# A change to a kernel

A Trainium2 kernel in raw Bass. Each change is traced through the code before it is run; then its result is given, and at the end why.

## The inputs

From the reference program:

~~~python
kernel_name = 'mk_macaron_d2_jaxref_r8_4f1001'
~~~

The reference program's inputs, by name, type and shape:

~~~text
L0_attn_hidden_states: float32 [4, 1024, 256]
L0_attn_Wq: float32 [2048, 256]
L0_attn_bq: float32 [2048]
L0_attn_Wk: float32 [512, 256]
L0_attn_bk: float32 [512]
L0_attn_Wv: float32 [512, 256]
L0_attn_bv: float32 [512]
L0_attn_Wo: float32 [256, 2048]
L0_ffn_weight: float32 [256, 256]
L0_ffn_bias: float32 [256]
L1_attn_w_qkv: float32 [256, 6144]
L1_attn_w_out: float32 [2048, 256]
L1_ffn_Wr: float32 [256, 1]
L1_ffn_br: float32 [1]
L1_ffn_W1: float32 [256, 1024]
L1_ffn_b1: float32 [1024]
L1_ffn_W2: float32 [1024, 256]
L1_ffn_b2: float32 [256]
~~~

## The kernel

This version passes the check below. Parts that the changes do not touch are left out, as marked.

~~~python
import concourse.bass as bass
from concourse import mybir
from contextlib import ExitStack
F32 = mybir.dt.float32
F32R = mybir.dt.float32r
BF16 = mybir.dt.bfloat16
ALU = mybir.AluOpType
ACT = mybir.ActivationFunctionType
AX = mybir.AxisListType
P = 128
B, S, D = 4, 1024, 256
KT = D // P
TB = S // P
NT = B * TB
H, HD = 16, 128
KVH = 4
GQ = H // KVH
CH = 512
# ... lines 19 to 23 left out
MAGIC = 1.5 * 2.0 ** 23
QMAX = 127.0
DFF = 4 * D
FT = DFF // P
TOPK = S // 8
def split3(nc, out, ah, al, bh, bl, start, stop):
    nc.tensor.matmul(out, al, bh, start=start, stop=False)
    nc.tensor.matmul(out, ah, bh, start=False, stop=False)
    return nc.tensor.matmul(out, ah, bl, start=False, stop=stop)
FIRST, MID, LAST, TAIL, AHEAD = "first", "mid", "last", "tail", "ahead"
class Shared:
    def __init__(self, nc, ctx):
        def sb(name, shape, dt):
            return ctx.enter_context(nc.sbuf_tensor(name, shape, dt))
        self.x = sb("x_resident", [P, NT, D], F32)
        self.ident = sb("ident", [P, P], F32)
# ... lines 40 to 45 left out
        self.stats = sb("ln_stats", [P, LNT, 6], F32)
# ... lines 47 to 49 left out
        self.rstd = sb("ln_rstd", [P, LNT], F32)
        self.nc = nc
        self.sems = []
    def sem(self, name):
        self.sems.append(self.nc.alloc_semaphore(name=name))
        return self.sems[-1]
# ... lines 56 to 59 left out
def setup_phase(nc, sh, x_in, w_in, bias_in):
    with ExitStack() as ctx:
        def sb(name, shape, dt):
            return ctx.enter_context(nc.sbuf_tensor(name, shape, dt))
# ... lines 64 to 70 left out
        ps_s = ctx.enter_context(nc.psum_tensor("ps_s", [P, D], F32))
# ... lines 72 to 122 left out
def aggregate(nc, dve, sh, s_mv, g, n=TB, lo=0):
    hi = lo + n
    mean_e, m2_e, mean_o, m2_o = (sh.stats[:, lo:hi, i] for i in (1, 2, 4, 5))
    nc.vector.tensor_tensor(sh.agg[:, 0, lo:hi], mean_e, mean_o, ALU.subtract).then_inc(s_mv, 1)
    nc.vector.tensor_tensor(sh.agg[:, 1, lo:hi], mean_e, mean_o, ALU.add).then_inc(s_mv, 1)
    nc.vector.tensor_tensor(sh.agg[:, 2, lo:hi], m2_e, m2_o, ALU.add)
    dve.wait_ge(s_mv, 5 * g + 2)
    nc.vector.scalar_tensor_tensor(sh.agg[:, 3, lo:hi], sh.agg[:, 0, lo:hi], 0.25, sh.agg[:, 0, lo:hi],
                                   ALU.mult, ALU.mult).then_inc(s_mv, 1)
    nc.vector.tensor_scalar(sh.mean[:, lo:hi], sh.agg[:, 1, lo:hi], 0.5, None, ALU.mult).then_inc(s_mv, 1)
    dve.wait_ge(s_mv, 5 * g + 3)
    nc.vector.scalar_tensor_tensor(sh.var[:, lo:hi], sh.agg[:, 2, lo:hi], 1.0 / D, sh.agg[:, 3, lo:hi],
                                   ALU.mult, ALU.add).then_inc(s_mv, 1)
def layernorm_tile(nc, sh, out, x_tile, j):
    return nc.vector.tensor_scalar(out, x_tile, sh.mean[:, j:j + 1], sh.rstd[:, j:j + 1], ALU.subtract, ALU.mult)
def x_tile(sh, t):
    return sh.x[:, bass.ds(t, 1), :].rearrange("p a d -> p (a d)")
def quant_ffn_phase(nc, sh, tag, batches):
    G = TB
    with ExitStack() as ctx:
        def sb(name, shape, dt):
            return ctx.enter_context(nc.sbuf_tensor(f"{tag}_{name}", shape, dt))
        xn = sb("xn", [P, G, D], F32)
        amax = sb("amax", [P, G], F32)
        scale = sb("scale", [P, 2, G], F32)
# ... lines 148 to 195 left out
        def _(pool):
            def rstd(g):
# ... lines 198 to 205 left out
            def add(g):
# ... lines 207 to 221 left out
        def _(act):
            def convert(g, first):
# ... lines 224 to 227 left out
                for j in range(G + 1):
                    if j < G:
                        nc.scalar.activation(qm[:, j, :], xn[:, j, :], ACT.Copy, scale=rec[:, j:j + 1],
                                             bias=MAGIC).then_inc(s_qm, 1)
# ... lines 232 to 265 left out
class Ln:
    def __init__(self, sh, tag):
        self.stats, self.mv, self.eps, self.rstd = (sh.sem(f"{tag}_{n}") for n in ("stats", "mv", "eps", "rstd"))
def ln_rstd(nc, pool, sh, ln, g, n=TB, lo=0):
    at = slice(lo, lo + n)
    pool.wait_ge(ln.mv, 5 * g + 5)
    nc.gpsimd.tensor_tensor(sh.rstd[:, at], sh.var[:, at], sh.eps[:, 0:n], ALU.add).then_inc(ln.eps, 1)
    pool.wait_ge(ln.eps, g + 1)
    nc.gpsimd.tensor_tensor(sh.rstd[:, at], sh.rstd[:, at], sh.mhalf[:, 0:n], ALU.pow).then_inc(ln.rstd, 1)
SC = float(HD) ** -0.5
# ... lines 276 to 278 left out
ROUTED_JOBS = {10: ("R", 0), 11: ("R", 1), 30: ("G", 0), 31: ("T", 0), 32: ("T", 1), 33: ("M1", 0), 34: ("M1", 1),
               35: ("M1", 2), 36: ("M1", 3), 37: ("HX", 0), 39: ("HX", 1), 41: ("M2", 0), 43: ("M2", 1), 45: ("M2", 2),
               47: ("M2", 3), 50: ("SC", 0), 51: ("SC", 1), 52: ("SC", 2), 53: ("SC", 3)}
QUANT_JOBS = {10: ("QT", 0), 12: ("QT", 1), 13: ("QP", 0), 14: ("QP", 1), 15: ("QP", 2), 16: ("QP", 3)}
TURN_JOBS = {5: ("X", 0), 6: ("X", 1), 7: ("X", 2), 8: ("X", 3)}
STEPS = {"QA": (QUANT_JOBS, 18), "QB": (QUANT_JOBS, 18), "FA": (ROUTED_JOBS, 55), "FB": (ROUTED_JOBS, 55), "X": (TURN_JOBS, 10)}
QUANT, ROUTED = ("QA", "QB"), ("FA", "FB")
# ... lines 286 to 291 stand in the diff
        self.rows, self.banks = rows, banks
        self.at, self.first, self.last = {}, {}, {}
        t = begin
        for kind, b, earliest in chain:
            t = max(t, earliest)
# ... lines 297 to 310 left out
        self.no = {}
# ... lines 312 to 314 left out
        self.place, self.claim, self.high, self.by_dve, self.by_act, self.taker = {}, {}, {}, {}, {}, []
# ... lines 316 to 324 left out
        self.at[t] = kind, b, s
        self.first.setdefault((kind, b), t)
        self.last[kind, b] = t
# ... lines 328 to 333 left out
        name, part = STEPS[kind][0][s]
# ... lines 335 to 346 left out
class Chain:
# ... lines 348 to 360 left out
        self.b1 = sb("b1", [P, FT], F32)
        self.b2 = sb("b2", [P, D], F32)
        self.wr = sb("wr", [P, D], F32)
        self.br = sb("br", [P, 1], F32)
        self.cols = sb("cols", [P, 2], F32)
        self.iota = sb("iota", [P, P], F32)
        self.before = sb("before", [P, P], F32)
        self.logit = sb("logit", [P, TB], F32)
        self.peak = sb("peak", [P, 1], F32)
        self.higher = sb("higher", [P, 3, TB], F32)
        self.part_rank = sb("part_rank", [P, TB], F32)
        self.rank = sb("rank", [P, TB], F32)
        self.sel = sb("sel", [P, TB], F32)
        self.ex = sb("ex", [P, TB], F32)
        self.weight = sb("weight", [P, TB], F32)
        self.zsum = sb("zsum", [P, 2], F32)
        self.amax = sb("amax", [P, TB], F32)
        self.scale = sb("scale", [P, TB], F32)
        self.rec = sb("rec", [P, TB], F32)
        self.zero, self.one = self.cols[:, 0:1], self.cols[:, 1:2]
        self.tiles = r1[:].rearrange("p (t d) -> p t d", t=TB)
        self.xs = r1[:, 0:2 * PAIR].rearrange("p (a d) -> p a d", a=2)
        self.gh, self.gl = (r1r[:, i * S:(i + 1) * S].rearrange("p (f t) -> p f t", f=FT) for i in range(2))
        self.row, self.hid = r2[:], r2[:]
        self.hot = r2[:].rearrange("p (t d) -> p t d", t=TB)
        self.qb = r2[:].bitcast(BF16).rearrange("p (t d) -> p t d", t=TB)
        self.hotT = r3r[:].rearrange("p (t d) -> p t d", t=TB)
        self.junk = r3[:].bitcast(BF16)
        self.qT = r3[:].bitcast(BF16).rearrange("p (t k d) -> p t k d", t=TB, k=KT)
        self.half = r4[:].rearrange("p (t d) -> p t d", t=2)
        self.fh, self.fl = (r4r[:, i * D:(i + 1) * D].rearrange("p (k t) -> p k t", k=KT) for i in range(2))
        self.g = r4[:].rearrange("p (f t) -> p f t", f=4)
        self.ofh, self.ofl = (r4r[:, i * D:(i + 1) * D] for i in range(2))
    def begin(self, sh, tag, plan, ps_job, tile):
        def sem(name):
            return sh.sem(f"{tag}_{name}")
        self.plan, self.ps_job, self.tile, self.own_emptied = plan, ps_job, tile, {}
        self.ln = Ln(sh, tag)
        self.made, self.high, self.taken, self.took = (sem(n) for n in ("made", "high", "taken", "took"))
        self.xs_set, self.w_hi, self.w_lo = sem("xs"), sem("w_hi"), sem("w_lo")
        self.q_xn, self.q_amax, self.q_sc, self.q_rec, self.q_qm, self.q_qb, self.q_bias, self.q_add = (
            sem(f"q_{n}") for n in ("xn", "amax", "scale", "rec", "qm", "qb", "bias", "add"))
        self.f_xn, self.f_dot, self.f_l, self.f_half, self.f_add, self.f_nm, self.f_e, self.f_cmp = (
            sem(f"f_{n}") for n in ("xn", "dot", "l", "half", "add", "nm", "e", "cmp"))
        self.f_part, self.f_rank, self.f_hot, self.f_sel, self.f_es, self.f_zs, self.f_zi, self.f_wt = (
            sem(f"f_{n}") for n in ("part", "rank", "hot", "sel", "es", "zs", "zi", "wt"))
        self.f_g, self.f_gh, self.f_gl, self.f_oh = (sem(f"f_{n}") for n in ("g", "gh", "gl", "oh"))
        self.f_ol = sem("f_ol")
# ... lines 409 to 417 left out
    def x(self, b, j):
        return self.sh_x[:, self.tile(b) + j, :]
# ... lines 420 to 437 left out
        for part, steps in ((W1, W1_STEPS), (W2, W2_STEPS)):
# ... lines 439 to 442 left out
def mlp_source(a, part, v):
    if part == W1:
        m, k = v % 8 // 2, v % 2
        return a["mlp_w1"][:, k * DFF + m * D:k * DFF + (m + 1) * D]
    return a["mlp_w2"][:, v % 8 * D:(v % 8 + 1) * D]
def split_mlp(nc, pool, c, part, v, src):
    hi, lo = weight_unit(c, part, v)
# ... lines 450 to 491 left out
        at = c.group(b, 2 * i, 2 * i + 2)
        nc.gpsimd.tensor_tensor(at, c.half, at, ALU.add).then_inc(c.f_add, 1)
def act_evict(nc, act, c, t):
    if not c.plan.job(t - 1):
        return
    kind, v, part = c.plan.job(t - 1)
    if kind in ("QP", "M2", "SC"):
        return
    act.wait_ge(c.made, c.plan.made(kind, v, part))
    src = c.bank(kind, v, part)
    if kind == "QT":
        nc.scalar.activation(c.qT[:, 4 * part:4 * part + 4].rearrange("p t k d -> p (t k d)"), src[:].bitcast(BF16),
                             ACT.Copy).then_inc(c.took, 1)
    elif kind == "X":
        nc.scalar.activation(c.xh[:, v % 2, :, PAIR // 2 * part:PAIR // 2 * (part + 1)],
                             src[:].rearrange("p (k t) -> p k t", k=KT), ACT.Copy).then_inc(c.high, 1)
    elif kind == "R":
        nc.scalar.activation(c.row[:, part * CH:(part + 1) * CH], src[:], ACT.Copy).then_inc(c.took, 1)
    elif kind == "G":
        act.wait_ge(c.f_add, 4 * v + 4)
        nc.scalar.activation(c.fh, src[:, 0:D].rearrange("p (k t) -> p k t", k=KT), ACT.Copy).then_inc(c.high, 1)
    elif kind == "T":
        nc.scalar.activation(c.hotT[:, 4 * part:4 * part + 4, :].rearrange("p t d -> p (t d)"), src[:],
                             ACT.Copy).then_inc(c.took, 1)
    elif kind == "M1":
        nc.scalar.activation(c.hid[:, part * D:(part + 1) * D], src[:, 0:D], ACT.Copy).then_inc(c.took, 1)
    else:
        if part:
            act.wait_ge(c.f_gl, 2 * v + 1)
        for j in range(4):
            last = nc.scalar.activation(c.g[:, j, :], src[:, j * P:(j + 1) * P], ACT.Gelu,
                                        bias=c.b1[:, 4 * part + j:4 * part + j + 1])
            last.then_inc(c.f_g if j < 3 else c.took, 1)
        act.wait_ge(c.f_g, 6 * v + 3 * part + 3)
        act.wait_ge(c.took, c.plan.by_act["HX", v, part])
        nc.scalar.activation(c.gh[:, 4 * part:4 * part + 4, :], c.g, ACT.Copy).then_inc(c.f_gh, 1)
def act_background(nc, act, c, t):
    if t not in c.plan.at:
        return
    kind, b, s = c.plan.at[t]
    n = c.plan.no[kind, b]
    if kind in QUANT:
        if s in (8, 10):
            if s == 8:
                act.wait_ge(c.q_rec, n + 1)
            for j in range(s // 2 * 4 - 16, s // 2 * 4 - 12):
                nc.scalar.activation(c.tiles[:, j, :], c.tiles[:, j, :], ACT.Copy, scale=c.rec[:, j:j + 1],
                                     bias=MAGIC).then_inc(c.q_qm, 1)
        if s in (9, 11):
            lo = 4 * (s == 11)
            act.wait_ge(c.q_qm, TB * n + lo + 4)
            nc.scalar.activation(c.qb[:, lo:lo + 4, :], c.tiles[:, lo:lo + 4, :], ACT.Copy, bias=-MAGIC).then_inc(c.q_qb, 1)
    if kind in ROUTED:
        if s in HALVES:
            i = HALVES.index(s)
            act.wait_ge(c.f_xn, TB * n + 2 * i + 2)
            if i:
                act.wait_ge(c.f_add, 4 * n + i)
            nc.scalar.activation(c.half, c.tiles[:, 2 * i:2 * i + 2, :], ACT.Copy, scale=0.5).then_inc(c.f_half, 1)
        if s == 14:
            act.wait_ge(c.f_nm, n + 1)
            nc.scalar.activation(c.ex[:], c.logit[:], ACT.Exp, bias=c.peak[:, 0:1]).then_inc(c.f_e, 1)
        if s == 49:
            act.wait_ge(c.taken, c.plan.by_dve["M2", n, 3])
            nc.scalar.activation(c.ofh, c.o[:], ACT.Copy).then_inc(c.f_oh, 1)
def dve_evict(nc, dve, sh, c, t):
    if not c.plan.job(t - 1):
        return
    kind, v, part = c.plan.job(t - 1)
    b = c.plan.at[t - 1][1]
    if kind in ACT_TAKES:
        return
    src = c.bank(kind, v, part)
    if kind in ("X", "G"):
        dve.wait_ge(c.high, c.plan.high[kind, v, part])
    else:
        dve.wait_ge(c.made, c.plan.made(kind, v, part))
    if kind == "QP":
        if part:
            dve.wait_ge(c.q_add, 4 * v + part)
        for i in range(2):
            last = nc.vector.scalar_tensor_tensor(c.half[:, i, :], src[:, i * D:(i + 1) * D],
                                                  c.scale[:, 2 * part + i:2 * part + i + 1], sh.ws_half[:], ALU.mult, ALU.mult)
        last.then_inc(c.taken, 1)
    elif kind == "X":
        at_ = (slice(None), v % 2, slice(None), slice(PAIR // 2 * part, PAIR // 2 * (part + 1)))
        nc.vector.tensor_tensor(c.xl[at_], src[:].rearrange("p (k t) -> p k t", k=KT), c.xh[at_].bitcast(F32),
                                ALU.subtract).then_inc(c.taken, 1)
    elif kind == "G":
        nc.vector.tensor_reduce(c.zsum[:, 0:1], src[:, D:D + TB], AX.X, ALU.add).then_inc(c.f_zs, 1)
        nc.vector.tensor_tensor(c.fl, src[:, 0:D].rearrange("p (k t) -> p k t", k=KT), c.fh.bitcast(F32),
                                ALU.subtract).then_inc(c.taken, 1)
        dve.wait_ge(c.f_zs, v + 1)
        nc.vector.reciprocal(c.zsum[:, 1:2], c.zsum[:, 0:1]).then_inc(c.f_zi, 1)
        dve.wait_ge(c.f_zi, v + 1)
        nc.vector.tensor_scalar(c.weight[:], c.ex[:], c.zsum[:, 1:2], 0.5, ALU.mult, ALU.mult).then_inc(c.f_wt, 1)
    elif kind == "M2":
        if part:
            dve.wait_ge(c.taken, c.plan.by_dve["M2", v, part - 1])
        nc.vector.tensor_tensor(c.o[:], src[:, 0:D], c.o[:] if part else c.b2[:], ALU.add).then_inc(c.taken, 1)
    else:
        if part == 0:
            dve.wait_ge(c.f_wt, v + 1)
            dve.wait_ge(c.f_add, 4 * v + 4)
        for i in range(2):
            tile = 2 * part + i
            x = c.x(b, tile)
            last = nc.vector.scalar_tensor_tensor(x, src[:, i * D:(i + 1) * D], c.weight[:, tile:tile + 1], x, ALU.mult, ALU.add)
        last.then_inc(c.taken, 1)
def dve_statistics(nc, dve, sh, c, kind, b, s):
    no = c.plan.ln_no[kind, b]
# ... lines 603 to 614 left out
def dve_compare(nc, dve, c, n, q):
    j, what = divmod(q, 3)
    own = c.logit[:, j:j + 1]
    if what == 0 and j:
        dve.wait_ge(c.f_cmp, 23 * n + 3 * j - 2)
        nc.vector.tensor_scalar(c.junk[:, 0:j * P], c.row[:, 0:j * P], own, None, ALU.is_ge, ALU.add,
                                accum_out=c.higher[:, 0, j:j + 1]).then_inc(c.f_cmp, 1)
    if what == 1:
        nc.vector.tensor_scalar(c.junk[:, j * P:S], c.row[:, j * P:S], own, None, ALU.is_gt, ALU.add,
                                accum_out=c.higher[:, 1, j:j + 1]).then_inc(c.f_cmp, 1)
# ... lines 625 to 637 left out
        part = s - 4
# ... lines 639 to 699 left out
    kind, v, part = c.plan.job(t)
# ... lines 701 to 703 left out
        turned = out[:].bitcast(BF16).rearrange("p (t k d) -> p t k d", t=4, k=KT)
# ... lines 705 to 731 left out
        last = nc.tensor.matmul(out[:, D:D + TB], c.one.to_broadcast([P, P]), c.ex[:], start=True, stop=True)
# ... lines 733 to 781 left out
        for s, part in N_STEPS.items():
# ... lines 783 to 792 left out
def linear_attention_phase(nc, sh, c, a):
    rows = linear_rows()
    BEGIN, END = -LOOP, LOOP * B
    plan = Plan(BEGIN, END + LAG + 2, lambda t: rows.get(t, []),
                [("QA", 2, 0), ("QA", 3, 0), ("QB", 0, LOOP + LAG + 2), ("FA", 0, 0), ("X", 0, 3 * LOOP + 1)], [], 8, step_claims)
    made, high, by_dve = plan.made, plan.high, plan.by_dve
    kv_time = {}
    for t in range(BEGIN, END):
        for kind, v, part in rows.get(t, []):
# ... lines 802 to 805 left out
        for kind, v, part in rows.get(t, []):
            if kind == "MADE":
                made_time[t] = 2 * v + part
    with ExitStack() as ctx:
        def sb(name, shape, dt):
            return ctx.enter_context(nc.sbuf_tensor(f"li_{name}", shape, dt))
        def pair(name, shape):
            return sb(f"{name}_hi", shape, F32R), sb(f"{name}_lo", shape, F32R)
        def sem(name):
            return sh.sem(f"li_{name}")
        KV = KVH * HD
        xh, xl, w_raw = c.xh, c.xl, c.tiles.rearrange("p t d -> p (t d)")
        xs = sb("xn", [P, PAIR], F32)
# ... lines 819 to 835 left out
        bias = sb("bias", [P, 2, H], F32)
# ... lines 837 to 843 left out
        ln = Ln(sh, "li")
# ... lines 845 to 851 left out
        s_q, s_uq, s_eq, s_f, s_ph, s_pl, s_y, s_norm, s_rn, s_x, s_y3, s_x3 = (sem(n) for n in (
            "q", "uq", "eq", "f", "ph", "pl", "y", "norm", "rn", "x", "y3", "x3"))
        s_raw = [sem("raw0"), sem("raw1")]
        s_split = sem("split")
# ... lines 856 to 990 left out
        def _(act):
# ... lines 992 to 1018 left out
            for t in range(BEGIN, plan.end):
# ... lines 1020 to 1024 left out
                if q_step(t):
# ... lines 1026 to 1029 left out
                    nc.scalar.activation(f[:, t % 2, :], c.own_bank(("QUERY", t)), ACT.Relu, scale=-1.0,
                                         bias=bias[:, 0, t // 2 % H:t // 2 % H + 1]).then_inc(s_uq, 1)
# ... lines 1032 to 1214 left out
UNITS = B * H
RING = 4
SLOTS = TB * UNITS
XS = 3
def head_jobs(u):
    own, nxt, last = 0 <= u < UNITS, u + 1 < UNITS, u >= 1
# ... lines 1221 to 1252 left out
def turned_tile(t):
    u, slot = divmod(t, TB)
    back, i = (u - 1, slot + TB - 2) if slot < 2 else (u, slot - 2)
    return (back, i) if 0 <= back < UNITS else None
def turns_at(t):
    if turned_tile(t):
        u, i = turned_tile(t)
        for number in (2 * TB * u + 2 * i, 2 * TB * u + 2 * i + 1):
            yield ("TURNED", number), "turn", number + 1
def attention_phase(nc, sh, c, a, out):
    WK, WQ, WV, WO = range(4)
# ... lines 1264 to 1270 stand in the diff
        def sb(name, shape, dt):
            return ctx.enter_context(nc.sbuf_tensor(f"at_{name}", shape, dt))
        def pair(name, shape):
            return sb(f"{name}_hi", shape, F32R), sb(f"{name}_lo", shape, F32R)
        def sem(name):
            return sh.sem(f"at_{name}")
# ... lines 1277 to 1280 left out
        qh, ql = pair("q", [P, S])
        kh, kl = pair("k", [P, 2, S])
        vh, vl = pair("v", [P, TB, 3, HD])
        ph, pl = pair("probT", [P, 2, TB, CH])
        oh, ol = pair("oT", [P, CH])
# ... lines 1286 to 1288 left out
        prob = sh.x[:, XS * TB:, :].rearrange("p (a t) d -> p a (t d)", a=2)
        ps_s = [ctx.enter_context(nc.psum_tensor(f"at_ps_s{i}", [P, S], F32)) for i in range(2)]
        ps_o = ctx.enter_context(nc.psum_tensor("at_ps_o", [P, CH], F32))
        ps_job = [ctx.enter_context(nc.psum_tensor(f"at_ps_job{i}", [P, CH], F32)) for i in range(3)]
        s_spill, s_back = sem("spill"), sem("back")
        s_raw = [sem(f"raw{i}") for i in range(RING)]
        s_wh, s_split = [sem(f"wh{i}") for i in range(4)], sem("split")
        s_w = [sem(f"w{i}") for i in range(4)]
        s_score, s_max, s_exp, s_rinv = (sem(n) for n in ("score", "max", "exp", "rinv"))
        s_pT, s_ph, s_pl = (sem(n) for n in ("pT", "ph", "pl"))
        s_o, s_oh, s_ol = (sem(n) for n in ("o", "oh", "ol"))
        s_out = sem("out")
# ... lines 1301 to 1306 stand in the diff
                dve.wait_ge(s_back, 16)
            if kind == "FB":
                dve.wait_ge(c.taken, by_dve["Y", b * H + H - 1, 3])
        c.ready = ready
        def head_slot(h):
            return 0 if h % 2 == 0 else 1 + h // 2 % 2
        def head_pair(vx, v, part):
            return vx[:, 2 * part:2 * part + 2, 0:2 + v % 2:1 + v % 2, :]
        def pieces(t):
            if t == 0:
                yield from ((WK, 0), (WV, 0), (WV, 1), (WQ, 0), (WK, 1))
            if 0 <= t < SLOTS + TB:
                u, slot = divmod(t, TB)
                if slot == 0 and u >= 1:
                    yield WO, u - 1
                if slot == 1 and u + 1 < UNITS:
                    yield WQ, u + 1
                if slot == 2 and u + 2 < UNITS:
                    yield WK, u + 2
                if slot == 6 and u % 2 == 0 and u + 2 < UNITS:
# ... lines 1327 to 1333 stand in the diff
        @block.sync
        def _(sp):
            ov = out.rearrange("(t p) d -> p t d", p=P)
            def store(b, lo, hi):
                sp.dma_start(ov[:, b * TB + lo:b * TB + hi, :], c.group(b, lo, hi)).then_inc(s_out, 16)
            sp.dma_start(ov[:, 3 * TB:4 * TB, :], sh.x[:, XS * TB:, :]).then_inc(s_spill, 16)
            n = 0
            for t in range(plan.begin, plan.end):
                for part, v in pieces(t):
                    if n >= RING:
                        sp.wait_ge(s_split, n - RING + 1)
                    sp.dma_start(raw[:, n % RING, :], piece_source(part, v)).then_inc(s_raw[n % RING], 16)
                    n += 1
                for b in range(B - 1):
                    if t == plan.last["FB", b]:
                        sp.wait_ge(c.taken, by_dve["SC", plan.no["FB", b], 3])
                        store(b, 0, TB)
                if t == plan.last["FB", 0] + 1:
                    sp.wait_ge(s_spill, 16)
# ... lines 1353 to 1360 stand in the diff
            nil = c.zero.to_broadcast([P, D])
            nil3 = c.zero.unsqueeze(1).to_broadcast([P, KT, HD])
            n = 0
            def split(part, v):
                src, none = raw[:, n % RING, :], nil
# ... lines 1366 to 1371 stand in the diff
                    hi, lo = (w[:, :, (v % 2) * HD:(v % 2 + 1) * HD] for w in (wvh, wvl))
                    src, none = src.rearrange("p (k d) -> p k d", k=KT), nil3
                    if v >= 2:
                        pool.wait_ge(c.made, made("V", v // 2 - 1, 3))
                else:
                    at = min(part, 2)
                    hi, lo = wh[:, at, :], wl[:, at, :]
                    if v >= 1:
                        kind, last = {WK: ("K", 1), WQ: ("Q", 1), WO: ("Y", 3)}[part]
                        pool.wait_ge(c.made, made(kind, v - 1, last))
                nc.gpsimd.tensor_tensor(hi, src, none, ALU.add).then_inc(s_wh[part], 1)
                pool.wait_ge(s_wh[part], v + 1)
                nc.gpsimd.tensor_tensor(lo, src, hi.bitcast(F32), ALU.subtract).then_inc(s_w[part], 1)
                pool.wait_ge(s_w[part], v + 1)
                nc.gpsimd.sem_inc(s_split, 1)
            for t in range(plan.begin, plan.end):
                for part, v in pieces(t):
# ... lines 1389 to 1394 stand in the diff
                act.wait_ge(s_pT, 2 * TB * u + 2 * i + half + 1)
                nc.scalar.activation(ph[:, i // TC, 4 * half:4 * half + 4, (i % TC) * P:(i % TC + 1) * P],
                                     c.turned_bank(2 * TB * u + 2 * i + half), ACT.Copy).then_inc(s_ph, 1)
            def job_high(u, slot, late=False):
                for at, kind, v, part, behind in heads[u]:
                    if kind == "Y" or behind != late or slot not in (None, at + late):
# ... lines 1401 to 1403 left out
                    if kind == "K":
                        nc.scalar.activation(kh[:, v % 2, part * CH:(part + 1) * CH], src, ACT.Copy).then_inc(c.high, 1)
                    elif kind == "Q":
                        nc.scalar.activation(qh[:, part * CH:(part + 1) * CH], src, ACT.Copy, scale=SC).then_inc(c.high, 1)
                    else:
                        nc.scalar.activation(head_pair(vh, v, part), src.rearrange("p (t a d) -> p t a d", t=2, a=2),
                                             ACT.Copy).then_inc(c.high, 1)
            def out_high(u, half):
                act.wait_ge(s_o, 2 * u + half + 1)
                nc.scalar.activation(oh[:], ps_o[:], ACT.Copy).then_inc(s_oh, 1)
            for t in range(plan.begin, plan.end):
# ... lines 1415 to 1422 stand in the diff
                turned = turned_tile(t)
                if turned:
                    back, i = turned
                    probT_high(back, i, 0)
                job_high(u, slot, late=True)
                act_evict(nc, act, c, t)
                act_background(nc, act, c, t)
                if turned:
                    probT_high(back, i, 1)
                if has_own:
                    act.wait_ge(s_max, TB * u + slot + 1)
                    if t == 0:
                        act.wait_ge(s_spill, 16)
                    nc.scalar.activation(prob[:, slot % 2, :], ps_s[slot % 2][:], ACT.Exp, bias=nmax[:, slot:slot + 1],
                                         accum_out=rsum[:, u % 2, slot:slot + 1]).then_inc(s_exp, 1)
# ... lines 1438 to 1443 stand in the diff
                dve.wait_ge(s_ph, 2 * TB * u + 2 * i + half + 1)
                at = (slice(None), i // TC, slice(4 * half, 4 * half + 4), slice((i % TC) * P, (i % TC + 1) * P))
                nc.vector.tensor_tensor(pl[at], c.turned_bank(2 * TB * u + 2 * i + half), ph[at].bitcast(F32),
                                        ALU.subtract).then_inc(s_pl, 1)
            def job_low(u, slot, late=False):
                for at, kind, v, part, behind in heads[u]:
# ... lines 1450 to 1452 left out
                    if kind == "Y":
                        dve.wait_ge(c.made, made(kind, v, part))
                        for j in range(2):
                            tile = 2 * part + j
                            x = c.x(v // H, tile)
                            last = nc.vector.scalar_tensor_tensor(x, src[:, j * D:(j + 1) * D], rinv[:, v % 2, tile:tile + 1],
# ... lines 1459 to 1462 left out
                    if kind == "K":
                        at_ = (slice(None), v % 2, slice(part * CH, (part + 1) * CH))
                        nc.vector.tensor_tensor(kl[at_], src, kh[at_].bitcast(F32), ALU.subtract).then_inc(c.taken, 1)
                    elif kind == "Q":
                        at_ = (slice(None), slice(part * CH, (part + 1) * CH))
                        nc.vector.scalar_tensor_tensor(ql[at_], src, SC, qh[at_].bitcast(F32), ALU.mult,
                                                       ALU.subtract).then_inc(c.taken, 1)
                    else:
                        nc.vector.tensor_tensor(head_pair(vl, v, part), src.rearrange("p (t a d) -> p t a d", t=2, a=2),
                                                head_pair(vh, v, part).bitcast(F32), ALU.subtract).then_inc(c.taken, 1)
            def out_low(u, half):
                dve.wait_ge(s_oh, 2 * u + half + 1)
                nc.vector.tensor_tensor(ol[:], ps_o[:], oh[:].bitcast(F32), ALU.subtract).then_inc(s_ol, 1)
            def inverse(u, half):
# ... lines 1477 to 1488 stand in the diff
                turned = turned_tile(t)
                if turned:
                    back, i = turned
                    probT_low(back, i, 0)
                job_low(u, slot, late=True)
                dve_evict(nc, dve, sh, c, t)
                if has_own:
                    dve.wait_ge(s_score, TB * u + slot + 1)
                    nc.vector.tensor_reduce(nmax[:, slot:slot + 1], ps_s[slot % 2][:], AX.X, ALU.max,
                                            negate=True).then_inc(s_max, 1)
                if turned:
# ... lines 1500 to 1502 left out
                if slot == 4 and has_own:
                    inverse(u, 0)
                if slot == 2 and has_last:
                    dve.wait_ge(s_rinv, 2 * u)
                if slot in (1, 5) and has_last:
# ... lines 1508 to 1513 stand in the diff
                for at, kind, v, part, _ in heads[u]:
                    if slot not in (None, at):
                        continue
                    out = claim(pe, c, kind, v, part)[:]
                    if kind in ("K", "Q"):
                        wpart, xpar = {"K": WK, "Q": WQ}[kind], v // H % 2
                        if part == 0:
                            pe.wait_ge(s_w[wpart], v + 1)
                        if kind == "K" and part == 0 and v % H == 0 and v:
                            pe.wait_ge(c.taken, by_dve["X", v // H, 3])
                        for k in range(KT):
                            last = split3(nc, out, wh[:, wpart, k * HD:(k + 1) * HD], wl[:, wpart, k * HD:(k + 1) * HD],
# ... lines 1526 to 1555 left out
            def turn(u, i, half):
                number = 2 * TB * u + 2 * i + half
                wait_emptied(pe, c, plan.claim["TURNED", number])
                turned = c.turned_bank(number)
# ... lines 1560 to 1563 left out
            def values(u, half, kt):
                last = split3(nc, ps_o[:], vh[:, kt, head_slot(u), :], vl[:, kt, head_slot(u), :],
                              ph[:, half, kt, :], pl[:, half, kt, :], start=(kt == 0), stop=(kt == TB - 1))
                if kt == TB - 1:
                    last.then_inc(s_o, 1)
            def values_part(u, slot, j):
# ... lines 1570 to 1573 left out
                elif 2 <= slot < 6 and u >= 1:
                    if slot == 2 and j == 0:
                        pe.wait_ge(s_pl, 2 * TB * u)
                        pe.wait_ge(s_ol, 2 * u - 1)
                    values(u - 1, 1, 2 * (slot - 2) + j)
                elif slot >= 6 and u < UNITS:
                    if slot == 6 and j == 0:
                        pe.wait_ge(s_pl, 2 * TB * u + 2 * TC)
                        pe.wait_ge(c.taken, by_dve["V", u // 2, 1])
                        if u >= 1:
                            pe.wait_ge(s_ol, 2 * u)
                    values(u, 0, 2 * (slot - 6) + j)
            for t in range(plan.begin, plan.end):
# ... lines 1587 to 1593 stand in the diff
                turned = turned_tile(t)
                if turned:
                    back, i = turned
                    pe.wait_ge(s_exp, TB * back + i + 1)
                    turn(back, i, 0)
                if has_own:
                    if TB * u + slot >= 2:
                        pe.wait_ge(s_exp, TB * u + slot - 1)
                    scores(u, slot)
                values_part(u, slot, 0)
                if turned:
                    turn(back, i, 1)
# ... lines 1606 to 1611 stand in the diff
        setup_phase(nc, sh, a["x"], a["ffn_w"], a["ffn_b"])
        quant_ffn_phase(nc, sh, "qa", 2)
        c = Chain(nc, sh, lambda name, shape, dt: ctx.enter_context(nc.sbuf_tensor(f"ch_{name}", shape, dt)))
        linear_attention_phase(nc, sh, c, a)
        sh.recycle()
# ... lines 1617 to 1653 left out
~~~

## The check

Each version is built for the chip and then run in the instruction-level simulator with its race detector on. The run must end, and the outputs must be finite and agree with the reference within bounds. A version can fail by a data race, a semaphore race, a deadlock, NaN or inf, wrong values, a read of memory that it has not written, or a refusal by the build. The simulator fills memory that was never written with NaN and refuses most reads of bytes that still belong to an earlier tile.

## Change 1, to the kernel above

~~~diff
--- before.py
+++ after.py
@@ -286,6 +286,7 @@
 ACT_TAKES = ("QT", "R", "T", "M1", "HX")
 HIGHS = ("K", "Q", "V", "X", "G", "N", "SUM", "TURN", "MADE")
 W1, W2 = "W1", "W2"
+LAST_W1, LAST_W2 = "LAST_W1", "LAST_W2"
 W1_STEPS, W2_STEPS = (31, 32, 34, 35), (40, 42, 44, 46)
 class Plan:
     def __init__(self, begin, end, rows, chain, tail, banks, own):
@@ -1264,7 +1265,7 @@
     heads = {u: head_jobs(u) for u in range(-1, UNITS + 1)}
     plan = Plan(0, SLOTS + TB, lambda t: attention_rows(heads, t),
                 [("QB", 1, 4), ("FA", 1, 0), ("X", 1, 0), ("QB", 2, 0), ("FA", 2, 0), ("X", 2, 0), ("FB", 0, TB * H + TB),
-                 ("QB", 3, 0), ("FA", 3, 0), ("X", 3, 0), ("FB", 1, 2 * TB * H + TB), ("FB", 2, 3 * TB * H + TB)], [("FB", 3)], 3, turns_at)
+                 ("QB", 3, 0), ("FA", 3, 0), ("X", 3, 0), ("FB", 1, 2 * TB * H + TB), ("FB", 2, 3 * TB * H + TB)], [], 3, turns_at)
     made, high, by_dve, by_act = plan.made, plan.high, plan.by_dve, plan.by_act
     w_in = a["attn_w"]
     with ExitStack() as ctx:
@@ -1301,6 +1302,29 @@
         c.begin(sh, "ac", plan, ps_job, lambda b: b % XS * TB)
         c.first_x = 1
         c.own_emptied = {"turn": s_pl}
+        LB = B - 1
+        ln = Ln(sh, "la")
+        (f_w, f_whi, f_xn, f_dot, f_l, f_x, f_row, f_cmp, f_prank, f_rank, f_hot, f_peak, f_e, f_sel, f_es) = (sem(f"last_{n}") for n in (
+            "w", "w_hi", "xn", "dot", "l", "x", "row", "cmp", "prank", "rank", "hot", "peak", "e", "sel", "es"))
+        (f_tA, f_hotT, f_got, f_fh, f_fl, f_z, f_zs, f_zi, f_wt, f_hid, f_hide, f_hx, f_g, f_gh, f_gl, f_m2, f_o, f_oh, f_ol, f_sc,
+         f_out) = (sem(f"last_{n}") for n in (
+            "turned", "hotT", "got", "fh", "fl", "z", "zs", "zi", "wt", "hid", "hid_out", "hx", "g", "gh", "gl", "m2", "o", "oh",
+            "ol", "sc", "out"))
+        spare = sh.x[:, XS * TB:XS * TB + 4, :].rearrange("p t d -> p (t d)").bitcast(BF16)
+        gelu = sh.x[:, XS * TB + 4:, :].rearrange("p t d -> p (t d)").rearrange("p (f t) -> p f t", f=FT)
+        row = ps_s[0]
+        got = ps_s[1][:].rearrange("p (k t) -> p k t", k=KT)[:, :, 0:P]
+        def last_weight(part, v):
+            if part == LAST_W1:
+                at = slice(v % 4 * D, (v % 4 + 1) * D)
+                return kh[:, v // 4, at], kl[:, v // 4, at]
+            if v < 4:
+                return vh[:, 2 * v:2 * v + 2, 1, :], vl[:, 2 * v:2 * v + 2, 1, :]
+            at = slice(v % 4 * D, (v % 4 + 1) * D)
+            return qh[:, at], ql[:, at]
+        LAST_PIECES = {SLOTS - 7: (LAST_W1, 0), SLOTS - 5: (LAST_W1, 2), SLOTS - 3: (LAST_W2, 0), SLOTS - 1: (LAST_W2, 2),
+                       SLOTS + 1: (LAST_W1, 4), SLOTS + 2: (LAST_W1, 6), SLOTS + 5: (LAST_W2, 4), SLOTS + 6: (LAST_W2, 6)}
+        last_order = {piece: i for i, piece in enumerate((part, v + i) for part, v in LAST_PIECES.values() for i in range(2))}
         block = ctx.enter_context(nc.Block())
         def ready(dve, kind, b):
             if kind == "QB" and b == 3:
@@ -1327,7 +1351,13 @@
                     yield WV, u + 2
                     yield WV, u + 3
             yield from mlp_pieces(c, t)
+            if t in LAST_PIECES:
+                part, v = LAST_PIECES[t]
+                yield part, v
+                yield part, v + 1
         def piece_source(part, v):
+            if part in (LAST_W1, LAST_W2):
+                return mlp_source(a, W1 if part == LAST_W1 else W2, v)
             if part in (W1, W2):
                 return mlp_source(a, part, v)
             return w_in[v % H, :, part * D:(part + 1) * D]
@@ -1353,8 +1383,8 @@
                     sp.wait_ge(s_out, 16)
                     sp.dma_start(c.group(3, 0, TB), ov[:, 3 * TB:4 * TB, :]).then_inc(s_back, 16)
             for j in range(TB // 2):
-                sp.wait_ge(c.taken, by_dve["SC", plan.no["FB", 3], j])
-                store(3, 2 * j, 2 * j + 2)
+                sp.wait_ge(f_out, 2 * j + 2)
+                store(LB, 2 * j, 2 * j + 2)
             sp.wait_ge(s_out, 16 * (B - 1 + TB // 2))
         @block.gpsimd
         def _(pool):
@@ -1366,6 +1396,23 @@
                 pool.wait_ge(s_raw[n % RING], 16 * (n // RING) + 16)
                 if part in (W1, W2):
                     split_mlp(nc, pool, c, part, v, src)
+                    nc.gpsimd.sem_inc(s_split, 1)
+                    return
+                if part in (LAST_W1, LAST_W2):
+                    hi, lo = last_weight(part, v)
+                    if v >= 4:
+                        pool.wait_ge(s_score, TB * UNITS)
+                    elif part == LAST_W1:
+                        pool.wait_ge(s_score, TB * (UNITS - 1))
+                    else:
+                        pool.wait_ge(s_o, 2 * (UNITS - 2))
+                    k = last_order[part, v] + 1
+                    if len(hi.shape) == 3:
+                        src, none = src.rearrange("p (k d) -> p k d", k=KT), nil3
+                    nc.gpsimd.tensor_tensor(hi, src, none, ALU.add).then_inc(f_whi, 1)
+                    pool.wait_ge(f_whi, k)
+                    nc.gpsimd.tensor_tensor(lo, src, hi.bitcast(F32), ALU.subtract).then_inc(f_w, 1)
+                    pool.wait_ge(f_w, k)
                     nc.gpsimd.sem_inc(s_split, 1)
                     return
                 if part == WV:
@@ -1389,6 +1436,13 @@
                     split(part, v)
                     n += 1
                 pool_background(nc, pool, sh, c, t)
+                if t == SLOTS + 3:
+                    ln_rstd(nc, pool, sh, ln, 0, 4, 0)
+            ln_rstd(nc, pool, sh, ln, 1, 4, 4)
+            for j in range(TB):
+                pool.wait_ge(f_xn, j + 1)
+                x = c.x(LB, j)
+                nc.gpsimd.scalar_tensor_tensor(x, c.tiles[:, j, :], 0.5, x, ALU.mult, ALU.add).then_inc(f_x, 1)
         @block.scalar
         def _(act):
             def probT_high(u, i, half):
@@ -1415,8 +1469,6 @@
                 if t == 0:
                     job_high(-1, None)
                 if t >= SLOTS + TB:
-                    act_evict(nc, act, c, t)
-                    act_background(nc, act, c, t)
                     continue
                 u, slot = divmod(t, TB)
                 has_last, has_own = u >= 1, u < UNITS
@@ -1438,6 +1490,32 @@
                 if slot in (1, 5) and has_last:
                     out_high(u - 1, slot // TC)
                 job_high(u, slot)
+            def hot_turned(h):
+                act.wait_ge(f_tA, h + 1)
+                nc.scalar.activation(c.hotT[:, 4 * h:4 * h + 4, :].rearrange("p t d -> p (t d)"), ps_job[1 + h][:],
+                                     ACT.Copy).then_inc(f_hotT, 1)
+            hot_turned(0)
+            act.wait_ge(f_got, 1)
+            nc.scalar.activation(c.fh, got, ACT.Copy).then_inc(f_fh, 1)
+            hot_turned(1)
+            act.wait_ge(f_peak, 1)
+            nc.scalar.activation(c.ex[:], c.logit[:], ACT.Exp, bias=c.peak[:, 0:1]).then_inc(f_e, 1)
+            nc.scalar.activation(gelu[:, 0, 0:1], c.one, ACT.Gelu).then_inc(f_g, 1)
+            for h in range(2):
+                act.wait_ge(f_hid, h + 1)
+                nc.scalar.activation(c.hid[:, h * CH:(h + 1) * CH], ps_s[0][:, h * CH:(h + 1) * CH], ACT.Copy).then_inc(f_hide, 1)
+            act.wait_ge(f_g, 1)
+            for h in range(2):
+                act.wait_ge(f_hx, h + 1)
+                for j in range(4):
+                    nc.scalar.activation(gelu[:, 4 * h + j, :], ps_job[1 + h][:, j * P:(j + 1) * P], ACT.Gelu,
+                                         bias=c.b1[:, 4 * h + j:4 * h + j + 1]).then_inc(f_g, 1)
+                act.wait_ge(f_g, 4 * h + 5)
+                if h == 0:
+                    act.wait_ge(f_x, TB)
+                nc.scalar.activation(c.gh[:, 4 * h:4 * h + 4, :], gelu[:, 4 * h:4 * h + 4, :], ACT.Copy).then_inc(f_gh, 1)
+            act.wait_ge(f_o, 1)
+            nc.scalar.activation(c.ofh, c.o[:], ACT.Copy).then_inc(f_oh, 1)
         @block.vector
         def _(dve):
             def probT_low(u, i, half):
@@ -1477,12 +1555,84 @@
                 dve.wait_ge(s_exp, TB * u + TC * half + TC)
                 at = (slice(None), u % 2, slice(TC * half, TC * half + TC))
                 nc.vector.reciprocal(rinv[at], rsum[at]).then_inc(s_rinv, 1)
+            def last_statistics(h):
+                dve.wait_ge(c.taken, by_dve["Y", UNITS - 1, 2 * h + 1])
+                for j in range(4 * h, 4 * h + 4):
+                    nc.vector.bn_stats(sh.stats[:, j, :], c.x(LB, j)).then_inc(ln.stats, 1)
+                dve.wait_ge(ln.stats, 4 * h + 4)
+                aggregate(nc, dve, sh, ln.mv, h, 4, 4 * h)
+            def last_logits(h):
+                dve.wait_ge(ln.rstd, h + 1)
+                for j in range(4 * h, 4 * h + 4):
+                    layernorm_tile(nc, sh, c.tiles[:, j, :], c.x(LB, j), j).then_inc(f_xn, 1)
+                for j in range(4 * h, 4 * h + 4):
+                    dve.wait_ge(f_xn, j + 1)
+                    nc.vector.tensor_tensor_reduce(out=spare[:, j * D:(j + 1) * D], in0=c.tiles[:, j, :], in1=c.wr[:], scale=1.0,
+                                                   scalar=0.0, op0=ALU.mult, op1=ALU.add,
+                                                   accum_out=c.logit[:, j:j + 1]).then_inc(f_dot, 1)
+                at = slice(4 * h, 4 * h + 4)
+                dve.wait_ge(f_dot, 4 * h + 4)
+                nc.vector.tensor_scalar(c.logit[:, at], c.logit[:, at], c.br[:, 0:1], None, ALU.add).then_inc(f_l, 1)
+            def last_compare(j, n):
+                own = c.logit[:, j:j + 1]
+                if n:
+                    dve.wait_ge(f_cmp, n)
+                if j:
+                    nc.vector.tensor_scalar(spare[:, 0:j * P], row[:, 0:j * P], own, None, ALU.is_ge, ALU.add,
+                                            accum_out=c.higher[:, 0, j:j + 1]).then_inc(f_cmp, 1)
+                nc.vector.tensor_scalar(spare[:, j * P:S], row[:, j * P:S], own, None, ALU.is_gt, ALU.add,
+                                        accum_out=c.higher[:, 1, j:j + 1]).then_inc(f_cmp, 1)
+                nc.vector.scalar_tensor_tensor(spare[:, S:S + P], row[:, j * P:(j + 1) * P], own, c.before[:],
+                                               ALU.is_equal, ALU.mult, accum_out=c.higher[:, 2, j:j + 1]).then_inc(f_cmp, 1)
+            def last_layer():
+                last_statistics(1)
+                last_logits(1)
+                dve.wait_ge(f_row, 2)
+                n = 0
+                for h in range(2):
+                    at = slice(4 * h, 4 * h + 4)
+                    for j in range(4 * h, 4 * h + 4):
+                        last_compare(j, n)
+                        n += 3 if j else 2
+                    dve.wait_ge(f_cmp, n)
+                    nc.vector.tensor_tensor(c.part_rank[:, at], c.higher[:, 0, at], c.higher[:, 1, at], ALU.add).then_inc(f_prank, 1)
+                    dve.wait_ge(f_prank, h + 1)
+                    nc.vector.tensor_tensor(c.rank[:, at], c.part_rank[:, at], c.higher[:, 2, at], ALU.add).then_inc(f_rank, 1)
+                    dve.wait_ge(f_rank, h + 1)
+                    for j in range(4 * h, 4 * h + 4):
+                        nc.vector.tensor_scalar(c.hot[:, j, :], c.iota[:], c.rank[:, j:j + 1], None, ALU.is_equal).then_inc(f_hot, 1)
+                nc.vector.tensor_reduce(c.peak[:], row[:], AX.X, ALU.max, negate=True).then_inc(f_peak, 1)
+                nc.vector.tensor_scalar(c.sel[:], c.rank[:], float(TOPK), None, ALU.is_lt).then_inc(f_sel, 1)
+                dve.wait_ge(f_fh, 1)
+                nc.vector.tensor_tensor(c.fl, got, c.fh.bitcast(F32), ALU.subtract).then_inc(f_fl, 1)
+                dve.wait_ge(f_e, 1)
+                dve.wait_ge(f_sel, 1)
+                nc.vector.tensor_tensor(c.ex[:], c.ex[:], c.sel[:], ALU.mult).then_inc(f_es, 1)
+                dve.wait_ge(f_z, 1)
+                nc.vector.tensor_reduce(c.zsum[:, 0:1], ps_job[0][:, 0:TB], AX.X, ALU.add).then_inc(f_zs, 1)
+                dve.wait_ge(f_zs, 1)
+                nc.vector.reciprocal(c.zsum[:, 1:2], c.zsum[:, 0:1]).then_inc(f_zi, 1)
+                dve.wait_ge(f_zi, 1)
+                nc.vector.tensor_scalar(c.weight[:], c.ex[:], c.zsum[:, 1:2], 0.5, ALU.mult, ALU.mult).then_inc(f_wt, 1)
+                for h in range(2):
+                    at = slice(4 * h, 4 * h + 4)
+                    dve.wait_ge(f_gh, h + 1)
+                    nc.vector.tensor_tensor(c.gl[:, at, :], gelu[:, at, :], c.gh[:, at, :].bitcast(F32), ALU.subtract).then_inc(f_gl, 1)
+                dve.wait_ge(f_m2, 1)
+                nc.vector.tensor_tensor(c.o[:], ps_o[:, 0:D], c.b2[:], ALU.add).then_inc(f_o, 1)
+                dve.wait_ge(f_oh, 1)
+                nc.vector.tensor_tensor(c.ofl, c.o[:], c.ofh.bitcast(F32), ALU.subtract).then_inc(f_ol, 1)
+                dve.wait_ge(f_wt, 1)
+                dve.wait_ge(f_x, TB)
+                for j in range(TB):
+                    dve.wait_ge(f_sc, j + 1)
+                    x = c.x(LB, j)
+                    nc.vector.scalar_tensor_tensor(x, ps_s[j // 4][:, j % 4 * D:(j % 4 + 1) * D], c.weight[:, j:j + 1], x,
+                                                   ALU.mult, ALU.add).then_inc(f_out, 1)
             for t in range(plan.begin, plan.end):
                 if t == 0:
                     job_low(-1, None)
                 if t >= SLOTS + TB:
-                    dve_evict(nc, dve, sh, c, t)
-                    dve_background(nc, dve, sh, c, t)
                     continue
                 u, slot = divmod(t, TB)
                 has_last, has_own = u >= 1, u < UNITS
@@ -1508,6 +1658,11 @@
                     out_low(u - 1, slot // TC)
                 job_low(u, slot)
                 dve_background(nc, dve, sh, c, t)
+                if t == SLOTS + 3:
+                    last_statistics(0)
+                if t == SLOTS + 5:
+                    last_logits(0)
+            last_layer()
         @block.tensor
         def _(pe):
             def job(u, slot):
@@ -1587,7 +1742,6 @@
                 if t == 0:
                     job(-1, None)
                 if t >= SLOTS + TB:
-                    pe_background(nc, pe, sh, c, t)
                     continue
                 u, slot = divmod(t, TB)
                 has_last, has_own = u >= 1, u < UNITS
@@ -1606,6 +1760,61 @@
                 values_part(u, slot, 1)
                 job(u, slot)
                 pe_background(nc, pe, sh, c, t)
+            def rows_out(h):
+                pe.wait_ge(f_l, h + 1)
+                for j in range(4 * h, 4 * h + 4):
+                    last = nc.tensor.transpose(row[:, j * P:(j + 1) * P], c.logit[:, j:j + 1].to_broadcast([P, P]), sh.ident[:])
+                last.then_inc(f_row, 1)
+            def gather(h):
+                pe.wait_ge(f_hot, 4 * h + 4)
+                for k in range(KT):
+                    for j in range(4 * h, 4 * h + 4):
+                        last = nc.tensor.matmul(got[:, k, :], c.tiles[:, j, k * P:(k + 1) * P], c.hot[:, j, :],
+                                                start=(j == 0), stop=(j == TB - 1))
+                if h:
+                    last.then_inc(f_got, 1)
+                for j in range(4):
+                    last = nc.tensor.transpose(ps_job[1 + h][:, j * P:(j + 1) * P], c.hot[:, 4 * h + j, :], sh.ident[:])
+                last.then_inc(f_tA, 1)
+            pe.wait_ge(s_exp, TB * UNITS)
+            rows_out(0)
+            pe.wait_ge(s_pl, 2 * TB * UNITS)
+            pe.wait_ge(c.taken, max(by_dve.values()))
+            pe.wait_ge(c.took, max(by_act.values()))
+            rows_out(1)
+            gather(0)
+            gather(1)
+            pe.wait_ge(f_fl, 1)
+            pe.wait_ge(f_peak, 1)
+            pe.wait_ge(f_cmp, 23)
+            for m in range(4):
+                pe.wait_ge(f_w, last_order[LAST_W1, 2 * m + 1] + 1)
+                for k in range(KT):
+                    last = split3(nc, ps_s[0][:, m * D:(m + 1) * D], c.fh[:, k, :], c.fl[:, k, :], *last_weight(LAST_W1, 2 * m + k),
+                                  start=(k == 0), stop=(k == KT - 1))
+                if m % 2:
+                    last.then_inc(f_hid, 1)
+            pe.wait_ge(f_es, 1)
+            nc.tensor.matmul(ps_job[0][:, 0:TB], c.one.to_broadcast([P, P]), c.ex[:], start=True, stop=True).then_inc(f_z, 1)
+            for h in range(2):
+                pe.wait_ge(f_hide, h + 1)
+                pe.wait_ge(f_hotT, h + 1)
+                for j in range(4):
+                    last = nc.tensor.transpose(ps_job[1 + h][:, j * P:(j + 1) * P], c.hid[:, (4 * h + j) * P:(4 * h + j + 1) * P],
+                                               sh.ident[:])
+                last.then_inc(f_hx, 1)
+            for h in range(2):
+                pe.wait_ge(f_gl, h + 1)
+                for i in range(4 * h, 4 * h + 4):
+                    pe.wait_ge(f_w, last_order[LAST_W2, i] + 1)
+                    last = split3(nc, ps_o[:, 0:D], c.gh[:, i, :], c.gl[:, i, :], *last_weight(LAST_W2, i),
+                                  start=(i == 0), stop=(i == FT - 1))
+            last.then_inc(f_m2, 1)
+            pe.wait_ge(f_ol, 1)
+            for j in range(TB):
+                at = ps_s[j // 4][:, j % 4 * D:(j % 4 + 1) * D]
+                nc.tensor.matmul(at, c.hotT[:, j, :], c.ofl, start=True, stop=False)
+                nc.tensor.matmul(at, c.hotT[:, j, :], c.ofh, start=False, stop=True).then_inc(f_sc, 1)
 def build(nc, a, out):
     with ExitStack() as ctx:
         sh = Shared(nc, ctx)
~~~

### Trace

1. Hunks in order.
 - Names `LAST_W1`, `LAST_W2`. The plan loses its tail `("FB", 3)`.
 - `attention_phase`: `LB = 3`, about 36 new semaphores; `spare` and `gelu` over `sh.x` tiles 24–27 and 28–31; `row = ps_s[0]`; `got` over `ps_s[1]`; `last_weight` over `kh/kl`, `vh/vl`, `qh/ql`; `LAST_PIECES`, `last_order`.
 - `pieces`, `piece_source`: 16 new weight pieces. Sync: the last stores wait on `f_out`.
 - Pool: the `LAST_*` split, two `ln_rstd` calls, eight `scalar_tensor_tensor`.
 - ACT, DVE, PE: work at `t >= SLOTS + TB` removed; straight-line tails added over `ps_s`, `ps_o`, `ps_job`, `c.tiles`, `c.hot`, `c.hid`, `c.gh/gl`, `c.fh/fl`, `c.ofh/ofl`.

2. Weight slots. UNITS = 64, SLOTS = 512. Pieces `LAST_W1` 0..3 go to `kh[:, 0]`. Keys use `v % 2`, so slot 0 last served unit 62. The wait `s_score >= TB * (UNITS - 1)` = 504 covers units 0..62. Pieces 4..7 go to slot 1 after 512. `LAST_W2` 0..3 go to `vh[:, 2v:2v+2, 1, :]`. `head_slot(61)` is 1 + 30 % 2 = 1, `head_slot(63)` is 2, `head_slot(62)` is 0. The last user is unit 61, and `s_o >= 124` is its second half. `qh` is taken after 512 scores. All three are free when written.

3. Order of pieces. `last_order` follows the dict: W1 0–3 get 0–3, W2 0–3 get 4–7, W1 4–7 get 8–11, W2 4–7 get 12–15. Emission times are 505, 507, 509, 511, 513, 514, 517, 518, the same order, so `k` matches `f_whi` and `f_w`. Can Pool's wait for 512 scores at t=513 block PE? The scores end at t=511 and `WO, 63` is split at t=512, before it. No cycle there.

4. Statistics. `last_statistics(0)` sits at t=515 and waits on `by_dve["Y", 63, 1]`, which DVE itself raises in `job_low`. The slot of that Y job is in `head_jobs`, which is left out, so that point stays unproved. Pool at t=515 waits `ln.mv >= 5`, exactly what `aggregate` gives for g=0; g=1 gives 10. `c.x(3, j)` is tile j, since 3 % 3 * 8 = 0.

5. `spare` and `gelu`. `prob` slot 0 is tiles 24–27 and slot 1 is 28–31. Could DVE write `spare` at t=517 while PE still transposes? Unit 63's tile 6 is turned at t=512 and DVE waits on `s_ph` for it in `probT_low`; `s_ph` follows `s_pT`. `gelu` is written by ACT after its own waits on `s_pT` for tile 7. `spare` holds 2048 bf16 elements and index 7*D+D = 2048 fits; the compare uses at most S+P = 1152. Each `last_compare` waits for all previous `f_cmp`, so same-engine overwrites are ordered.

6. Counts. Compares: j=0 gives 2, seven others give 3 each, 23 in all, and PE waits `f_cmp >= 23`. `f_g`: 1, then 5, then 9 against `4 * h + 5`. `f_hot` reaches 8. `f_hid`, `f_hx`, `f_gh`, `f_gl` each step once per half.

7. Cycle search over the tail. PE `gather(1)` → ACT `fh` → DVE `fl` → PE hidden layer. ACT `ex` follows `f_peak`, which DVE raises before its wait on `f_fh`. PE's `f_es` needs `f_e`, which ACT raises before waiting on `f_hid`. `f_x` needs Pool after `f_xn >= 8`, raised early by DVE. No cycle appears.

8. Aliases. `c.gh` overlays `c.tiles`: ACT waits `f_x >= 8` (Pool's reads) and earlier `f_got` (PE's reads). `c.hid` overlays `c.hot`: `f_hid` follows the gather and transposes on PE, and matmuls complete in program order per the Trainium skill's TensorE page. `ofh` and `ofl` replace `fh` and `fl` after `f_m2`. These close.

9. Pool's `nc.gpsimd.scalar_tensor_tensor` has SBUF operands only, and an immediate scalar, so no PSUM rule is broken. Printed Pool arithmetic is `tensor_tensor`. Whether the build takes this opcode on Pool is not shown; the Trainium skill does not say. It remains a risk.

10. PSUM banks, first half of the tail. A bank is 512 fp32 columns; `ps_s[i]` has two. `row` is filled completely before DVE waits `f_row >= 2`. `got[:, k, :]` starts at columns 0 and 512, one bank per k, and is read after `f_got`; ACT's read precedes DVE's through `f_fh`. In the hidden layer, `if m % 2: last.then_inc(f_hid, 1)` raises only after both 256-column pieces of a bank. ACT reads columns 0–511 while PE writes 512–1023: different banks. The transposes into `ps_job[1 + h]` raise after the fourth. All keep one engine per bank.

11. PSUM banks, final scatter. PE runs `at = ps_s[j // 4][:, j % 4 * D:(j % 4 + 1) * D]` and ends every tile with `.then_inc(f_sc, 1)`. Tile 0 is columns 0–255 of `ps_s[0]`, tile 1 is 256–511: the same 2 KiB bank, all four quadrants. DVE runs `dve.wait_ge(f_sc, j + 1)` and reads tile j. At `f_sc` = 1 DVE may read tile 0. Does anything hold PE from tile 1? Between j=0 and j=1 the loop has no wait, so PE issues the two matmuls for tile 1 at once. DVE's read of columns 0–255 and PE's write of 256–511 share a bank and nothing orders them. Pairs 2/3, 4/5 and 6/7 repeat it; j=3 to 4 crosses to `ps_s[1]`.

12. Can an earlier DVE wait delay the read until PE is past the bank? Before the loop DVE waits `f_wt`, `f_x` and its own `f_ol` work. PE starts the scatter at `f_ol >= 1`, raised by DVE shortly before, so DVE stands at `f_sc >= 1` when tile 0 finishes. The Trainium skill's PSUM page says a TensorE write and a VectorE read in one bank and quadrant collide even at disjoint columns, and that hardware does not arbitrate. The replaced SC eviction reads both tiles of a 512-column bank and raises `c.taken` after the second, a different granularity.

13. Weighing. Values, counts and aliases trace correctly. The Y slot and the Pool opcode stay open. The definite fault is step 11: four banks in which PE writes the odd tile while DVE is released to read the even one, on every schedule in the sense that no order exists. The forecast is a PSUM bank conflict, reported as a data race; a build refusal of the Pool opcode would come sooner but is only possible.

Verdict before the run: it fails with a data race (chance of passing: 27 in 100).

### Result

The version was refused by the build.

~~~text
ValueError: I-14661: Engine Pool is invalid for TensorScalarPtr instruction. Must be DVE. A scalar_tensor_tensor runs only on the Vector engine (DVE), and the compiler refuses the program. Use nc.vector.scalar_tensor_tensor
  line 1860, in kernel: build(nc, aps, out)
  line 1826, in build: attention_phase(nc, sh, c, a, out)
  line 1389, in attention_phase: @block.gpsimd
  line 1445, in _: nc.gpsimd.scalar_tensor_tensor(x, c.tiles[:, j, :], 0.5, x, ALU.mult, ALU.add).then_inc(f_x, 1)
~~~

## Trying a fix

Step 9 named this risk: line 1445, Pool's `nc.gpsimd.scalar_tensor_tensor` into `x`, becomes the refused TensorScalarPtr (I-14661). The repair forms the same sum on DVE, raising `f_x` before DVE waits on `f_gh`. Step 11's bank conflict, hidden by the refusal, is closed by waiting for both tiles.

~~~diff
--- before.py
+++ after.py
@@ -1440,8 +1440,4 @@
                     ln_rstd(nc, pool, sh, ln, 0, 4, 0)
             ln_rstd(nc, pool, sh, ln, 1, 4, 4)
-            for j in range(TB):
-                pool.wait_ge(f_xn, j + 1)
-                x = c.x(LB, j)
-                nc.gpsimd.scalar_tensor_tensor(x, c.tiles[:, j, :], 0.5, x, ALU.mult, ALU.add).then_inc(f_x, 1)
         @block.scalar
         def _(act):
@@ -1609,4 +1605,7 @@
                 dve.wait_ge(f_sel, 1)
                 nc.vector.tensor_tensor(c.ex[:], c.ex[:], c.sel[:], ALU.mult).then_inc(f_es, 1)
+                for j in range(TB):
+                    x = c.x(LB, j)
+                    nc.vector.scalar_tensor_tensor(x, c.tiles[:, j, :], 0.5, x, ALU.mult, ALU.add).then_inc(f_x, 1)
                 dve.wait_ge(f_z, 1)
                 nc.vector.tensor_reduce(c.zsum[:, 0:1], ps_job[0][:, 0:TB], AX.X, ALU.add).then_inc(f_zs, 1)
@@ -1626,5 +1625,5 @@
                 dve.wait_ge(f_x, TB)
                 for j in range(TB):
-                    dve.wait_ge(f_sc, j + 1)
+                    dve.wait_ge(f_sc, j // 2 * 2 + 2)
                     x = c.x(LB, j)
                     nc.vector.scalar_tensor_tensor(x, ps_s[j // 4][:, j % 4 * D:(j % 4 + 1) * D], c.weight[:, j:j + 1], x,
~~~

DVE has already waited for `f_xn` up to 8, so tiles and layernorm reads are settled, and `f_x` still reaches 8 before ACT overwrites `c.tiles`. Nothing before the new loop needs `f_x`, so no cycle arises. The scatter wait takes 2, 4, 6, 8 and PE never waits for DVE there. What remains is that the refusal stopped the build before the ACT, DVE and PE tails, where left-out helpers or scheduling could hide another fault. Chance of passing: 71 in 100.

The patched version passed the check.

The run confirms that the build takes the sum on DVE and that the whole tail passes; it was not run on a chip. This cures the refused engine rather than quieting the check. Pool gives up the residual sum, which can no longer overlap DVE's other work. The `f_sc` wait gives up DVE's read of an even tile during PE's write of the odd one. No run tested that wait alone, so neither its need in the check nor its effect is proven separately.

## Why change 1 failed

The deciding rule comes from the message: a `scalar_tensor_tensor` runs only on the Vector engine. SBUF operands and an immediate scalar do not lift it. Before the change the two-instruction form protected these lines: ACT scaled into `c.half`, and Pool ran only `tensor_tensor`.

On a chip. The build refuses this version, so no program exists and nothing reaches a chip.

The trace in hindsight. Step 9 stood on the failing line and left it open, noting only that "Printed Pool arithmetic is `tensor_tensor`", and step 13 ranked a refusal as merely possible. The printed code offered stronger evidence: every other printed `scalar_tensor_tensor` is on `nc.vector`, and the passing kernel forms the same half-scaled residual in two instructions, `nc.scalar.activation(c.half, ..., scale=0.5)` and `nc.gpsimd.tensor_tensor(at, c.half, at, ALU.add)`. That detour fits an engine restriction, though the code does not state its reason. A refusal by the build also precedes any race, so the verdict of a data race was wrong.

The scatter conflict of steps 11 and 12 was never run: the first version was not built, and the patched version waits for `f_sc` at `j // 2 * 2 + 2`, so both tiles of a bank are finished first. The runs therefore do not show whether the check would report it. The PSUM page's bank rule supports the finding. Step 13 limits its "every schedule" to "in the sense that no order exists": the missing order is certain, the overlap is not.

To carry over. When a change moves an operation to another engine, check that the engine accepts that instruction before tracing order; a `scalar_tensor_tensor` on `nc.gpsimd` is refused, and a passing kernel that does the same sum in two instructions, the scaling on ACT and the add on Pool, is a hint of it.
